# A change to a kernel

A Trainium2 kernel in Tile. Each change is traced through the code before it is run; then its result is given, and at the end why.

## The inputs

From the reference program:

~~~python
kernel_name = 'mk_flamingo_gated_d1_seqx_r8_77eb4d'
~~~

The reference program's inputs, by name, type and shape:

~~~text
x: float32 [8, 256, 128]
ctx_1024: float32 [8, 256, 128]
g_xattn: float32 [1]
g_ffn: float32 [1]
L0_xattn_Wq: float32 [128, 128]
L0_xattn_bq: float32 [128]
L0_xattn_Wk: float32 [128, 128]
L0_xattn_bk: float32 [128]
L0_xattn_Wv: float32 [128, 128]
L0_xattn_bv: float32 [128]
L0_xattn_Wo: float32 [128, 128]
L0_xattn_bo: float32 [128]
L0_ffn_Wqkv: float32 [6, 128, 3072]
L0_ffn_q_scale: float32 [6, 64]
L0_ffn_k_scale: float32 [6, 64]
L0_ffn_Wo: float32 [6, 1024, 128]
L0_ffn_ln_g: float32 [6, 128]
L0_ffn_ln_b: float32 [6, 128]
L0_ffn_W1: float32 [6, 128, 682]
L0_ffn_b1: float32 [6, 682]
L0_ffn_W2: float32 [6, 341, 128]
L0_ffn_b2: float32 [6, 128]
~~~

## The kernel

This version passes the check below. Parts that the changes do not touch are left out, as marked.

~~~python
from contextlib import ExitStack
import numpy as np
import concourse.bass as bass
import concourse.tile as tile
from concourse import mybir
from concourse.masks import make_identity
from concourse._compat import with_exitstack
F32 = mybir.dt.float32
BF16 = mybir.dt.bfloat16
I32 = mybir.dt.int32
AF = mybir.ActivationFunctionType
ALU = mybir.AluOpType
AX = mybir.AxisListType
PSUM = bass.MemoryType.PSUM
P = 128
B, T, D = 8, 256, 128
NT = T // P
XH, XD = 16, 8
DEPTH, HEADS, DH, WIN = 6, 16, 64, 32
INNER = HEADS * DH
NPAIR = HEADS // 2
FF = int(D * 4 * 2 / 3)
FCH = [(0, 128), (128, 128), (256, FF - 256)]
EPS = 1e-5
MASKED = -1e30
@with_exitstack
def tile_gated_block(ctx: ExitStack, tc: tile.TileContext, a: dict, out: bass.AP):
    nc = tc.nc
    const = ctx.enter_context(tc.tile_pool(name="const", bufs=1))
    state = ctx.enter_context(tc.tile_pool(name="state", bufs=1))
    wpool = ctx.enter_context(tc.tile_pool(name="weights", bufs=2))
    small = ctx.enter_context(tc.tile_pool(name="small", bufs=4))
    ident = const.tile([P, P], F32, name="ident")
    make_identity(nc, ident)
    ident_b = const.tile([P, P], BF16, name="ident_b")
    nc.vector.tensor_copy(ident_b, ident)
    half_neg = const.tile([P, 4], F32, name="half_neg")
    nc.gpsimd.memset(half_neg, -0.5)
    gate = {}
    for n in ("g_xattn", "g_ffn"):
        raw = const.tile([P, 1], F32, name=f"raw_{n}")
        nc.gpsimd.dma_start(raw, a[n].partition_broadcast(P))
        gate[n] = const.tile([P, 1], F32, name=f"tanh_{n}")
        nc.scalar.activation(gate[n], raw, AF.Tanh)
    def load_const(name, shape, src, dtype=F32):
        t = const.tile(shape, dtype, name=name)
        nc.gpsimd.dma_start(t, src)
        return t
    rope = {
        n: load_const(n, [P, NT, DH], a[n].rearrange("(t p) d -> p t d", p=P))
        for n in ("c_cos_q", "c_sin_q", "c_cos_k", "c_sin_k")
    }
    mask = load_const("mask", [P, WIN + P], a["c_mask"], BF16)
    mask_own = const.tile([P, 4, P], BF16, name="mask_own")
    mask_ext = const.tile([P, 3, WIN + P], BF16, name="mask_ext")
    for i in range(4):
        nc.vector.tensor_copy(mask_own[:, i, :], mask[:, WIN:])
    for i in range(3):
        nc.vector.tensor_copy(mask_ext[:, i, :], mask)
    qk_scale = {
        n: load_const(n, [P, DEPTH, DH], a[f"L0_ffn_{n}"].partition_broadcast(P))
        for n in ("q_scale", "k_scale")
    }
    with nc.allow_non_contiguous_dma(reason="small vectors onto partitions"):
        ln_g = load_const("ln_g", [P, DEPTH], a["L0_ffn_ln_g"].rearrange("l p -> p l"))
        ln_b = load_const("ln_b", [P, DEPTH], a["L0_ffn_ln_b"].rearrange("l p -> p l"))
        b2 = load_const("b2", [P, DEPTH], a["L0_ffn_b2"].rearrange("l p -> p l"))
        b1 = const.tile([P, 2, 3, DEPTH], F32, name="b1")
        for s in range(2):
            for c, (o, n) in enumerate(FCH):
                nc.gpsimd.dma_start(
                    b1[:n, s, c, :],
                    a["L0_ffn_b1"][:, s * FF + o : s * FF + o + n].rearrange("l p -> p l"),
                )
    x1 = [state.tile([P, NT, D], F32, name=f"x1_{b}") for b in range(B)]
# ... lines 76 to 94 stand in the diff
        for i, s in enumerate(srcs):
            stats = small.tile([P, 6], F32, tag="stats", name="stats")
            nc.vector.bn_stats(stats, s)
            nc.vector.bn_aggr(mv[:, i, :], stats)
        rstd = small.tile([P, n], F32, tag=f"rstd{tag}", name="rstd")
        nc.vector.tensor_scalar(rstd, mv[:, :, 1], EPS, None, ALU.add)
        nc.gpsimd.tensor_tensor(rstd, rstd, half_neg[:, :n], ALU.pow)
        for i, s in enumerate(srcs):
            nc.vector.tensor_scalar(
                dst[:, i, :], s, mv[:, i, 0:1], rstd[:, i : i + 1], ALU.subtract, ALU.mult
            )
    def load_layer(l):
        w = {}
        w["qkv"] = wpool.tile([P, 3 * INNER], F32, tag="qkv", name="w_qkv")
        for i in range(3):
            nc.sync.dma_start(
                w["qkv"][:, i * INNER : (i + 1) * INNER],
                a["L0_ffn_Wqkv"][l][:, i * INNER : (i + 1) * INNER],
            )
        w["o"] = wpool.tile([P, NPAIR, D], F32, tag="o", name="w_o")
        nc.sync.dma_start(w["o"], a["L0_ffn_Wo"][l].rearrange("(c p) d -> p c d", p=P))
        w["1"] = wpool.tile([P, 2 * FF], F32, tag="w1", name="w_1")
        nc.sync.dma_start(w["1"], a["L0_ffn_W1"][l])
        w["2"] = wpool.tile([P, 3, D], F32, tag="w2", name="w_2")
        for c, (o, n) in enumerate(FCH):
            nc.sync.dma_start(w["2"][:n, c, :], a["L0_ffn_W2"][l][o : o + n, :])
        for s in ("q", "k"):
            sc = qk_scale[f"{s}_scale"][:, l : l + 1, :]
            for n in ("cos", "sin"):
                w[n + s] = wpool.tile([P, NT, DH], F32, tag=n + s, name=n + s)
            nc.gpsimd.tensor_tensor(
                w["cos" + s], rope[f"c_cos_{s}"], sc.to_broadcast([P, NT, DH]), ALU.mult
            )
            for lo, hi in ((0, 32), (32, 0)):
                nc.gpsimd.tensor_tensor(
                    w["sin" + s][:, :, lo : lo + 32],
                    rope[f"c_sin_{s}"][:, :, lo : lo + 32],
                    sc[:, :, hi : hi + 32].to_broadcast([P, NT, 32]),
                    ALU.mult,
                )
        return w
    with ExitStack() as c1:
        xc = c1.enter_context(tc.tile_pool(name="x_const", bufs=1))
        io = c1.enter_context(tc.tile_pool(name="x_io", bufs=2))
        wk = c1.enter_context(tc.tile_pool(name="x_work", bufs=2))
        pp = c1.enter_context(tc.tile_pool(name="x_probs", bufs=10))
        ps_s = c1.enter_context(tc.tile_pool(name="x_ps_s", bufs=2, space=PSUM))
        ps_o = c1.enter_context(tc.tile_pool(name="x_ps_o", bufs=2, space=PSUM))
        ps_m = c1.enter_context(tc.tile_pool(name="x_ps_m", bufs=2, space=PSUM))
        w_nat = {}
        for n in ("Wq", "Wk", "Wv", "Wo"):
            w_nat[n] = xc.tile([P, D], F32, name=f"nat_{n}")
            nc.sync.dma_start(w_nat[n], a[f"L0_xattn_{n}"])
        bias_pad = {}
        for n in ("bq", "bk"):
            bias_pad[n] = xc.tile([P, 4], F32, name=f"pad_{n}")
            nc.vector.memset(bias_pad[n], 0.0)
            src = a[f"L0_xattn_{n}"].rearrange("(g j i) -> j i g", j=4, i=XD)
            for j in range(4):
                nc.gpsimd.dma_start(bias_pad[n][32 * j : 32 * j + XD, :], src[j])
        row8 = xc.tile([1, 4], F32, name="row8")
        nc.vector.memset(row8, 1.0)
        for j in range(4):
            nc.sync.dma_start(bias_pad["bk"][32 * j + XD : 32 * j + XD + 1, :], row8)
        bias_row = {}
        for n in ("bv", "bo"):
            bias_row[n] = xc.tile([P, D], F32, name=f"row_{n}")
            nc.gpsimd.dma_start(bias_row[n], a[f"L0_xattn_{n}"].partition_broadcast(P))
        w_t = {}
        for n in ("Wq", "Wk", "Wv", "Wo"):
            pt = ps_m.tile([P, D], F32, tag="m", name="pw")
            nc.tensor.transpose(pt, w_nat[n], ident)
            if n in ("Wq", "Wk"):
                w_t[n] = xc.tile([P, 4, 4, 32], F32, name=f"t_{n}")
                nc.vector.memset(w_t[n], 0.0)
                nc.vector.tensor_copy(
                    w_t[n][:, :, :, 0:XD], pt.rearrange("p (g j i) -> p g j i", g=4, j=4)
                )
            else:
                w_t[n] = xc.tile([P, D], F32, name=f"t_{n}")
                nc.vector.tensor_copy(w_t[n], pt)
        v_aug, nmaxp = [], []
        for i in range(2):
            v_aug.append(xc.tile([P, NT, XH, 32], F32, name=f"v_aug{i}"))
            nc.vector.memset(v_aug[i], 0.0)
            nc.vector.memset(v_aug[i][:, :, :, XD : XD + 1], 1.0)
            nmaxp.append(xc.tile([P, NT, 4, 4, 32], F32, name=f"nmaxp{i}"))
            nc.gpsimd.memset(nmaxp[i], 0.0)
        def cross(b):
            xin = io.tile([P, NT, D], F32, tag="xin", name="xin")
            cin = io.tile([P, NT, D], F32, tag="cin", name="cin")
            nc.sync.dma_start(xin, a["x"][b].rearrange("(t p) d -> p t d", p=P))
            nc.sync.dma_start(cin, a["ctx_1024"][b].rearrange("(t p) d -> p t d", p=P))
            y = wk.tile([P, NT, D], F32, tag="y", name="y")
            layer_norm(y, [xin[:, t, :] for t in range(NT)], "x")
            act_t = {}
            for n, src in (("y", y), ("c", cin)):
                pt = ps_m.tile([P, T], F32, tag="m", name="pt")
                for t in range(NT):
                    nc.tensor.transpose(pt[:, t * P : (t + 1) * P], src[:, t, :], ident)
                act_t[n] = wk.tile([P, T], F32, tag=f"{n}T", name=f"{n}T")
                nc.scalar.copy(act_t[n], pt)
            qT = wk.tile([P, 4, T], F32, tag="qT", name="qT")
            kT = wk.tile([P, 4, T], F32, tag="kT", name="kT")
            for g2 in range(2):
                for dst, wn, src, bias in (
                    (qT, "Wq", "y", "bq"),
                    (kT, "Wk", "c", "bk"),
                ):
                    pm = ps_m.tile([P, 2, T], F32, tag="m", name="pm")
                    for i in range(2):
                        g = 2 * g2 + i
                        nc.tensor.matmul(
                            pm[:, i, :],
# ... lines 209 to 213 left out
                    for i in range(2):
                        g = 2 * g2 + i
                        if dst is qT:
                            nc.vector.tensor_scalar(
                                qT[:, g, :], pm[:, i, :], bias_pad[bias][:, g : g + 1],
                                XD ** -0.5, ALU.add, ALU.mult,
                            )
                        else:
                            nc.vector.tensor_scalar(
                                kT[:, g, :], pm[:, i, :], bias_pad[bias][:, g : g + 1],
                                None, ALU.add,
                            )
            v = v_aug[b % 2]
            pm = ps_m.tile([P, NT, D], F32, tag="m", name="pv")
            for t in range(NT):
                nc.tensor.matmul(
                    pm[:, t, :], act_t["c"][:, t * P : (t + 1) * P], w_t["Wv"],
                    start=True, stop=True,
                )
            for t in range(NT):
                nc.vector.tensor_tensor(
                    v[:, t, :, :XD], pm[:, t, :].rearrange("p (h d) -> p h d", d=XD),
                    bias_row["bv"].rearrange("p (h d) -> p h d", d=XD), ALU.add,
                )
            nmax = nmaxp[b % 2]
            for t in range(NT):
                for g0 in (0, 2):
                    for j0 in (0, 2):
                        pss = ps_s.tile([P, 2, 2, T], F32, tag="s", name="pss")
                        for i in range(2):
                            for jj in range(2):
                                r0 = 32 * (j0 + jj)
                                nc.tensor.matmul(
                                    pss[:, jj, i, :],
                                    qT[r0 : r0 + 32, g0 + i, t * P : (t + 1) * P],
                                    kT[r0 : r0 + 32, g0 + i, :],
                                    start=True, stop=True,
                                )
                        nc.vector.tensor_reduce(
                            nmax[:, t, g0 : g0 + 2, j0 : j0 + 2, XD : XD + 1].rearrange(
                                "p g j o -> p j g o"
                            ),
                            pss, AX.X, ALU.max, negate=True,
                        )
                pn = ps_m.tile([P, 4, P], F32, tag="m", name="pn")
                for g in range(4):
                    nc.tensor.transpose(
                        pn[:, g, :], nmax[:, t, g].rearrange("p j i -> p (j i)"), ident
                    )
                q = qT[:, :, t * P : (t + 1) * P]
                nc.vector.tensor_tensor(q, pn, q, ALU.add)
            yield
            oT = wk.tile([P, 4, T], F32, tag="oT4", name="oT4")
            for g0 in (0, 2):
                prT = {}
                for kt in range(NT):
                    for j0 in (0, 2):
                        pss = ps_s.tile([P, 2, 2, T], F32, tag="s", name="pssT")
                        for i in range(2):
                            for jj in range(2):
                                r0 = 32 * (j0 + jj)
                                nc.tensor.matmul(
                                    pss[:, jj, i, :],
                                    kT[r0 : r0 + 32, g0 + i, kt * P : (kt + 1) * P],
                                    qT[r0 : r0 + 32, g0 + i, :],
                                    start=True, stop=True,
                                )
                        pr = pp.tile([P, 2, 2, T], F32, tag="pr", name="prT")
                        nc.scalar.activation(pr, pss, AF.Exp)
                        prT[kt, j0] = pr
                po = ps_o.tile([P, 2, T], F32, tag="o", name="po")
                for i in range(2):
                    for kt in range(NT):
                        for j in range(4):
                            nc.tensor.matmul(
                                po[32 * j : 32 * (j + 1), i, :],
                                v[:, kt, 4 * (g0 + i) + j, :],
                                prT[kt, j - j % 2][:, j % 2, i, :],
                                start=(kt == 0), stop=(kt == NT - 1),
                            )
                nc.scalar.copy(oT[:, g0 : g0 + 2, :], po)
            y2 = wk.tile([P, NT, D], F32, tag="y2", name="y2")
            for t in range(NT):
                po = ps_m.tile([P, XH, 32], F32, tag="m", name="pon")
                for g in range(4):
                    nc.tensor.transpose(
                        po[:, 4 * g : 4 * (g + 1), :].rearrange("p h i -> p (h i)"),
                        oT[:, g, t * P : (t + 1) * P], ident,
                    )
                rs = small.tile([P, XH, 1], F32, tag="x_rs", name="rs")
                nc.vector.reciprocal(rs, po[:, :, XD : XD + 1])
                o = wk.tile([P, XH, XD], F32, tag="o", name="o")
                nc.vector.tensor_tensor(
                    o, po[:, :, :XD], rs.to_broadcast([P, XH, XD]), ALU.mult
                )
                pt = ps_m.tile([P, P], F32, tag="m", name="pot")
                nc.tensor.transpose(pt, o.rearrange("p h d -> p (h d)"), ident)
                oTt = wk.tile([P, P], F32, tag="oT", name="oT")
                nc.scalar.copy(oTt, pt)
                pm = ps_m.tile([P, D], F32, tag="m", name="pout")
                nc.tensor.matmul(pm, oTt, w_t["Wo"], start=True, stop=True)
                att = wk.tile([P, D], F32, tag="att", name="att")
                nc.vector.tensor_tensor(att, pm, bias_row["bo"], ALU.add)
                nc.vector.scalar_tensor_tensor(
                    x1[b][:, t, :], att, gate["g_xattn"], xin[:, t, :], ALU.mult, ALU.add
                )
            layer_norm(y2, [x1[b][:, t, :] for t in range(NT)], "x")
            pt = ps_m.tile([P, T], F32, tag="m", name="pst")
            for t in range(NT):
                nc.tensor.transpose(pt[:, t * P : (t + 1) * P], y2[:, t, :], ident)
            nc.vector.tensor_copy(st[b][0:64, 0:T], pt[0:64, :])
            nc.vector.tensor_copy(st[b][64:128, 1 : T + 1], pt[64:128, :])
            yield
        seqs = [cross(b) for b in range(B)]
        for b in range(B + 1):
            if b < B:
                next(seqs[b])
            if b == 0:
                w = load_layer(0)
            if b > 0:
                next(seqs[b - 1])
    wk = ctx.enter_context(tc.tile_pool(name="work", bufs=2))
    tmp = ctx.enter_context(tc.tile_pool(name="tmp", bufs=2))
    pp = ctx.enter_context(tc.tile_pool(name="probs", bufs=3))
    ps_p = ctx.enter_context(tc.tile_pool(name="ps_p", bufs=2, space=PSUM))
    ps_s = ctx.enter_context(tc.tile_pool(name="ps_s", bufs=2, space=PSUM))
    ps_m = ctx.enter_context(tc.tile_pool(name="ps_m", bufs=2, space=PSUM))
# ... lines 341 to 346 stand in the diff
            if bias is None:
                nc.vector.tensor_tensor(s, pm[lo : lo + 64, :], s, ALU.add)
            else:
# ... lines 350 to 495 stand in the diff
                    for par in range(2):
                        h = 2 * pair + par
                        o = po[par * DH : (par + 1) * DH, c, :]
                        nc.tensor.matmul(
                            o[:, P:] if kt else o[:, : P + WIN],
                            v[:, kt, h * DH : (h + 1) * DH],
# ... lines 502 to 562 stand in the diff
            pt = ps_m.tile([P, NT, 64], F32, tag="m", name="pres")
            for t in range(NT):
                nc.tensor.transpose(
                    pt[:, t, :],
                    st[b][lo : lo + 64, t * P + c : (t + 1) * P + c],
                    ident[lo : lo + 64, lo : lo + 64],
                )
            nc.vector.scalar_tensor_tensor(
                res[:, :, lo : lo + 64], pt, gate["g_ffn"], x1[b][:, :, lo : lo + 64],
                ALU.mult, ALU.add,
            )
        nc.sync.dma_start(out[b].rearrange("(t p) d -> p t d", p=P), res)
def _constants():
    f = np.float32
    half = np.arange(0, DH, 2, dtype=f)
    inv_freq = f(1.0) / f(10000.0) ** (half / f(DH))
    t = np.arange(T, dtype=f)
    freqs = t[:, None] * inv_freq[None, :]
    freqs = np.concatenate([freqs, freqs], -1)
    base = (half + f(0.4 * DH)) / f(1.4 * DH)
    power = (t - f(T // 2)) / f(WIN // 2)
    scale = base[None, :] ** power[:, None]
    scale = np.concatenate([scale, scale], -1)
    cos, sin = np.cos(freqs), np.sin(freqs)
    sin = np.concatenate([-sin[:, : DH // 2], sin[:, DH // 2 :]], -1)
    qk = f(8.0)
    i, j = np.arange(P)[:, None], np.arange(P + WIN)[None, :] - WIN
    win = i // WIN * WIN
    seen = (j <= i) & (j >= i - WIN) & (j >= win - WIN)
    mask = np.where(seen, f(0.0), f(MASKED)).astype(mybir.dt.np(BF16))
    return {
        "c_cos_q": (cos * scale * qk).astype(f),
        "c_sin_q": (sin * scale * qk).astype(f),
        "c_cos_k": (cos / scale).astype(f),
        "c_sin_k": (sin / scale).astype(f),
        "c_mask": mask,
    }
def kernel(**inputs):
    import concourse.bacc as bacc
    from concourse.bass_utils import run_bass_kernel_spmd
    arrays = {n: np.ascontiguousarray(v) for n, v in inputs.items()}
    arrays.update(_constants())
    nc = bacc.Bacc("TRN2", target_bir_lowering=False, num_devices=1)
    aps = {
        n: nc.dram_tensor(f"in_{n}", v.shape, mybir.dt.from_np(v.dtype), kind="ExternalInput").ap()
        for n, v in arrays.items()
    }
    out = nc.dram_tensor("out", (B, T, D), F32, kind="ExternalOutput").ap()
    with tile.TileContext(nc) as tc:
        tile_gated_block(tc, aps, out)
    r = run_bass_kernel_spmd(nc, [{f"in_{n}": v for n, v in arrays.items()}], core_ids=[0])
    return r.results[0]["out"]
~~~

## The check

Each version is built for the chip and then run in the instruction-level simulator with its race detector on. The run must end, and the outputs must be finite and agree with the reference within bounds. A version can fail by a data race, a semaphore race, a deadlock, NaN or inf, wrong values, a read of memory that it has not written, or a refusal by the build. The simulator fills memory that was never written with NaN and refuses most reads of bytes that still belong to an earlier tile. Tile gives a tile its slot at its first write; tiles of one tag take their slots in the order in which the code first writes them, while other ready work may be reordered; a deadlock over slots is found when the kernel is built.

## Change 1, to the kernel above

~~~diff
--- before.py
+++ after.py
@@ -76,19 +76,6 @@
     st = [state.tile([P, T + 1], F32, name=f"st_{b}") for b in range(B)]
     for b in range(B):
         nc.gpsimd.memset(st[b][64:, 0:1], 0.0)
-    def inverse_sqrt(x, least):
-        x = x.rearrange("p i h -> p (i h)")
-        y = small.tile([P, 2 * HEADS], F32, tag="rn", name="rn")
-        t = small.tile([P, 2 * HEADS], F32, tag="rn_t", name="rn_t")
-        nc.vector.tensor_scalar(x, x, least, None, ALU.max)
-        yi = y.bitcast(I32)
-        nc.vector.tensor_scalar(yi, x.bitcast(I32), 1, None, ALU.logical_shift_right)
-        nc.vector.tensor_scalar(yi, yi, -1.0, float(0x5F3759DF), ALU.mult, ALU.add)
-        for _ in range(3):
-            nc.vector.tensor_tensor(t, x, y, ALU.mult)
-            nc.vector.scalar_tensor_tensor(t, t, -0.5, y, ALU.mult, ALU.mult)
-            nc.vector.scalar_tensor_tensor(y, t, 1.5, y, ALU.add, ALU.mult)
-        return y.rearrange("p (i h) -> p i h", i=2)
     def layer_norm(dst, srcs, tag):
         n = len(srcs)
         mv = small.tile([P, n, 2], F32, tag=f"mv{tag}", name="mv")
@@ -341,6 +328,20 @@
     prT0 = state.tile([P, HEADS, P + WIN], F32, name="prT0")
     prT1 = state.tile([P, HEADS, P], F32, name="prT1")
     nc.gpsimd.memset(prT0[: P - WIN, :, P:], 0.0)
+    GROUPS = [(0, 0, 4), (0, 4, 4), (1, 0, 3), (1, 3, 3), (1, 6, 2)]
+    def columns(t):
+        return {
+            2 * (g0 + i) + par: 2 * g0 + par * n + i
+            for gt, g0, n in GROUPS
+            if gt == t
+            for par in range(2)
+            for i in range(n)
+        }
+    col0, col1 = columns(0), columns(1)
+    SLOTS = 5
+    pieces = []
+    def at(k, time, fn, *args):
+        pieces.append((k * SLOTS + time, len(pieces), fn, args))
     def add_to_stream(b, pm, bias=None):
         for lo, c in ((0, 0), (64, 1)):
             s = st[b][lo : lo + 64, c : c + T]
@@ -350,146 +351,179 @@
                 nc.vector.scalar_tensor_tensor(
                     s, pm[lo : lo + 64, :], bias[lo : lo + 64, :], s, ALU.add, ALU.add
                 )
-    def project(b, t, w, qT, kT, v):
-        xs = st[b][:, t * P : (t + 1) * P]
-        ss = small.tile([P, 2, HEADS], F32, tag="ss", name="ss")
-        rot = []
-        for i, s in enumerate(("q", "k")):
-            sq = tmp.tile([P, HEADS, DH], F32, tag="sq", name="sq", bufs=1)
-            u = tmp.tile([P, HEADS, DH], F32, tag="u", name="u", bufs=3)
-            r = tmp.tile([P, HEADS, DH], F32, tag="r", name="r")
-            for c in range(2):
-                o = i * INNER + c * 512
-                hs = slice(c * 8, (c + 1) * 8)
-                pj = ps_p.tile([P, 8, DH], F32, tag="pj", name="pj")
-                nc.tensor.matmul(pj, xs, w["qkv"][:, o : o + 512], start=True, stop=True)
-                nc.scalar.activation(sq[:, hs, :], pj, AF.Square)
-                nc.vector.tensor_tensor(
-                    u[:, hs, :], pj, w["cos" + s][:, t : t + 1, :].to_broadcast([P, 8, DH]),
-                    ALU.mult,
-                )
-                swapped = pj.rearrange("p h (two d) -> p h two d", two=2)[:, :, ::-1, :]
-                nc.vector.tensor_tensor(
-                    r[:, hs, :].rearrange("p h (two d) -> p h two d", two=2), swapped,
-                    w["sin" + s][:, t : t + 1, :]
-                    .rearrange("p o (two d) -> p o two d", two=2)
-                    .to_broadcast([P, 8, 2, DH // 2]),
-                    ALU.mult,
-                )
-            nc.vector.tensor_reduce(ss[:, i, :], sq, AX.X, ALU.add)
-            nc.gpsimd.tensor_tensor(u, u, r, ALU.add)
-            rot.append(u)
-        for c in range(2):
-            o = 2 * INNER + c * 512
+    def sequence(k, l, b, weights):
+        c_ = {}
+        def project(c, half):
+            t, i, s = CHUNKS[c]
+            w = weights[l]
+            if half == 0:
+                c_["sq", c] = tmp.tile([P, HEADS, DH], F32, tag="sq", name="sq", bufs=1)
+                c_["u", c] = tmp.tile([P, HEADS, DH], F32, tag="u", name="u", bufs=5)
+                c_["r", c] = tmp.tile([P, HEADS, DH], F32, tag="r", name="r")
+            o = i * INNER + half * 512
+            pj = ps_p.tile([P, 8, DH], F32, tag="pj", name="pj")
+            c_["pj", c, half] = pj
+            nc.tensor.matmul(
+                pj, st[b][:, t * P : (t + 1) * P], w["qkv"][:, o : o + 512],
+                start=True, stop=True,
+            )
+        def square(c, half):
+            hs = slice(half * 8, (half + 1) * 8)
+            nc.scalar.activation(c_["sq", c][:, hs, :], c_["pj", c, half], AF.Square)
+        def rotate(c, half):
+            t, i, s = CHUNKS[c]
+            w = weights[l]
+            hs = slice(half * 8, (half + 1) * 8)
+            pj = c_.pop(("pj", c, half))
+            nc.vector.tensor_tensor(
+                c_["u", c][:, hs, :], pj,
+                w["cos" + s][:, t : t + 1, :].to_broadcast([P, 8, DH]), ALU.mult,
+            )
+            swapped = pj.rearrange("p h (two d) -> p h two d", two=2)[:, :, ::-1, :]
+            nc.vector.tensor_tensor(
+                c_["r", c][:, hs, :].rearrange("p h (two d) -> p h two d", two=2), swapped,
+                w["sin" + s][:, t : t + 1, :]
+                .rearrange("p o (two d) -> p o two d", two=2)
+                .to_broadcast([P, 8, 2, DH // 2]),
+                ALU.mult,
+            )
+        def squares_sum(c):
+            t, i, s = CHUNKS[c]
+            if c == 0:
+                c_["ss"] = small.tile([P, NT, 2, HEADS, 2], F32, tag="ss", name="ss")
+            nc.vector.tensor_reduce(c_["ss"][:, t, i, :, 0], c_.pop(("sq", c)), AX.X, ALU.add)
+        def rotate_add(c):
+            u = c_["u", c]
+            nc.gpsimd.tensor_tensor(u, u, c_.pop(("r", c)), ALU.add)
+        def norms():
+            ss = c_.pop("ss").rearrange("p t i h x -> p (t i h) x")[:, :, 0]
+            nc.scalar.activation(ss, ss, AF.Sqrt)
+            c_["nrm"] = ss
+        def norms_inverse():
+            ss = c_.pop("nrm")
+            nc.vector.tensor_scalar(ss, ss, 1e-12, None, ALU.max)
+            rn = small.tile([P, NT, 2, HEADS], F32, tag="rn", name="rn")
+            nc.vector.reciprocal(rn.rearrange("p t i h -> p (t i h)"), ss)
+            c_["rn"] = rn
+        def normalize(c):
+            t, i, s = CHUNKS[c]
+            u = c_["u", c]
+            rn = c_["rn"][:, t, i, :].unsqueeze(2).to_broadcast([P, HEADS, DH])
+            nc.gpsimd.tensor_tensor(u, u, rn, ALU.mult)
+        def qk_transpose(c, half):
+            uf = c_["u", c].rearrange("p h d -> p (h d)")
+            pt = ps_m.tile([P, 4, P], F32, tag="m", name="pqt")
+            for j in range(4):
+                cc = half * 4 + j
+                nc.tensor.transpose(pt[:, j, :], uf[:, cc * P : (cc + 1) * P], ident)
+            c_["pqt", c, half] = pt
+        def qk_evacuate(c, half):
+            t, i, s = CHUNKS[c]
+            n = s + "T"
+            if n not in c_:
+                c_[n] = wk.tile([P, NPAIR, T], F32, tag=n, name=n)
+            nc.scalar.copy(
+                c_[n][:, half * 4 : half * 4 + 4, t * P : (t + 1) * P], c_.pop(("pqt", c, half))
+            )
+        def v_project(t, half):
+            w = weights[l]
+            o = 2 * INNER + half * 512
             pj = ps_p.tile([P, 512], F32, tag="pj", name="pv")
-            nc.tensor.matmul(pj, xs, w["qkv"][:, o : o + 512], start=True, stop=True)
-            nc.scalar.copy(v[:, t, c * 512 : (c + 1) * 512], pj)
-        rn = inverse_sqrt(ss, 1e-24)
-        for i, (eng, dst) in enumerate(((nc.vector, qT), (nc.vector, kT))):
-            u = rot[i]
-            eng.tensor_tensor(
-                u, u, rn[:, i, :].unsqueeze(2).to_broadcast([P, HEADS, DH]), ALU.mult
-            )
-            uf = u.rearrange("p h d -> p (h d)")
-            for c4 in range(2):
-                pt = ps_m.tile([P, 4, P], F32, tag="m", name="pqt")
-                for c in range(4):
-                    cc = c4 * 4 + c
-                    nc.tensor.transpose(pt[:, c, :], uf[:, cc * P : (cc + 1) * P], ident)
-                nc.scalar.copy(dst[:, c4 * 4 : c4 * 4 + 4, t * P : (t + 1) * P], pt)
-    GROUPS = ([(0, 4), (4, 4)], [(0, 3), (3, 3), (6, 2)])
-    def columns(t):
-        return {
-            2 * (g0 + i) + par: 2 * g0 + par * n + i
-            for g0, n in GROUPS[t]
-            for par in range(2)
-            for i in range(n)
-        }
-    def attend(t, qT, kT):
-        nk = P if t == 0 else P + WIN
-        k0 = 0 if t == 0 else P - WIN
-        msk = mask_own if t == 0 else mask_ext
-        nmax = small.tile([P, HEADS], F32, tag="nmax", name="nmax")
-        sums = small.tile([P, HEADS], F32, tag="sums", name="sums")
-        rs = small.tile([P, HEADS], F32, tag="rs", name="rs")
-        def scores(g0, n):
-            sl = slice(2 * g0, 2 * g0 + 2 * n)
+            nc.tensor.matmul(
+                pj, st[b][:, t * P : (t + 1) * P], w["qkv"][:, o : o + 512],
+                start=True, stop=True,
+            )
+            c_["pv", t, half] = pj
+        def v_evacuate(t, half):
+            if "v" not in c_:
+                c_["v"] = wk.tile([P, NT, INNER], F32, tag="v", name="v")
+            nc.scalar.copy(c_["v"][:, t, half * 512 : (half + 1) * 512], c_.pop(("pv", t, half)))
+        def scores(g):
+            t, g0, n = GROUPS[g]
+            nk = P if t == 0 else P + WIN
+            k0 = 0 if t == 0 else P - WIN
+            msk = mask_own if t == 0 else mask_ext
+            if g in (0, 2):
+                for x in ("nmax", "sums", "rs"):
+                    c_[x, t] = small.tile([P, HEADS], F32, tag=x, name=x)
             pss = ps_s.tile([P, 2, 512], F32, tag="s", name="pss")
             pss = pss[:, :, : n * nk].rearrange("p a (h k) -> p a h k", k=nk)
+            c_["pss", g] = pss
             for par in range(2):
                 nc.tensor.matmul(pss[:, par], ident_b, msk[:, :n, :], start=True, stop=False)
             for i in range(n):
                 for par in range(2):
                     nc.tensor.matmul(
                         pss[:, par, i, :],
-                        qT[par * DH : (par + 1) * DH, g0 + i, t * P : (t + 1) * P],
-                        kT[par * DH : (par + 1) * DH, g0 + i, k0 : k0 + nk],
+                        c_["qT"][par * DH : (par + 1) * DH, g0 + i, t * P : (t + 1) * P],
+                        c_["kT"][par * DH : (par + 1) * DH, g0 + i, k0 : k0 + nk],
                         start=False,
                         stop=(i == n - 1),
                     )
+        def maxima(g):
+            t, g0, n = GROUPS[g]
             nc.vector.tensor_reduce(
-                nmax[:, sl].rearrange("p (a h) -> p a h", a=2), pss, AX.X, ALU.max, negate=True
-            )
+                c_["nmax", t][:, 2 * g0 : 2 * (g0 + n)].rearrange("p (a h) -> p a h", a=2),
+                c_["pss", g], AX.X, ALU.max, negate=True,
+            )
+        def exponentials(g):
+            t, g0, n = GROUPS[g]
+            nk = P if t == 0 else P + WIN
             pr = pp.tile([P, 8 * P], F32, tag="pr", name="pr")
             pr = pr[:, : 2 * n * nk].rearrange("p (c k) -> p c k", k=nk)
+            c_["pr", g] = pr
+            pss = c_.pop(("pss", g))
             for par in range(2):
                 for i in range(n):
                     c = par * n + i
+                    col = slice(2 * g0 + c, 2 * g0 + c + 1)
                     nc.scalar.activation(
                         pr[:, c, :], pss[:, par, i, :], AF.Exp,
-                        bias=nmax[:, 2 * g0 + c : 2 * g0 + c + 1],
-                        accum_out=sums[:, 2 * g0 + c : 2 * g0 + c + 1],
+                        bias=c_["nmax", t][:, col], accum_out=c_["sums", t][:, col],
                     )
-            nc.vector.reciprocal(rs[:, sl], sums[:, sl])
+        def sums_inverse(g):
+            t, g0, n = GROUPS[g]
+            sl = slice(2 * g0, 2 * (g0 + n))
+            nc.vector.reciprocal(c_["rs", t][:, sl], c_["sums", t][:, sl])
+        def divide(g):
+            t, g0, n = GROUPS[g]
+            nk = P if t == 0 else P + WIN
+            rs = c_["rs", t][:, 2 * g0 : 2 * (g0 + n)]
+            pr = c_["pr", g]
             nc.gpsimd.tensor_tensor(
-                pr, pr, rs[:, sl].unsqueeze(2).to_broadcast([P, 2 * n, nk]), ALU.mult
-            )
-            return pr
-        def transposed(g0, n, pr):
+                pr, pr, rs.unsqueeze(2).to_broadcast([P, 2 * n, nk]), ALU.mult
+            )
+        def p_transpose(g, par):
+            t, g0, n = GROUPS[g]
+            nk = P if t == 0 else P + WIN
+            pt = ps_m.tile([P, 4, P], F32, tag="m", name="ppt")
+            for i in range(n):
+                nc.tensor.transpose(pt[:, i, :], c_["pr", g][:, par * n + i, nk - P :], ident)
+            c_["ppt", g, par] = pt
+        def p_evacuate(g, par):
+            t, g0, n = GROUPS[g]
+            c0 = 2 * g0 + par * n
+            dst = prT1 if t else prT0
+            nc.vector.tensor_copy(dst[:, c0 : c0 + n, :P], c_.pop(("ppt", g, par))[:, :n, :])
+        def corners(g):
+            t, g0, n = GROUPS[g]
+            pr = c_["pr", g]
             for par in range(2):
-                c0 = 2 * g0 + par * n
-                pt = ps_m.tile([P, 4, P], F32, tag="m", name="ppt")
-                for i in range(n):
-                    nc.tensor.transpose(pt[:, i, :], pr[:, par * n + i, nk - P :], ident)
-                dst = prT1 if t else prT0
-                nc.vector.tensor_copy(dst[:, c0 : c0 + n, :P], pt[:, :n, :])
-            if t:
-                where = columns(0)
-                for par in range(2):
-                    for i in range(n):
-                        at = where[2 * (g0 + i) + par]
-                        if i and at == last + 1:
-                            run += 1
-                        else:
-                            if i:
-                                corner(par * n + i - run, last - run + 1, run, pr)
-                            run = 1
-                        last = at
-                    corner(par * n + n - run, last - run + 1, run, pr)
-        def corner(c, at, n, pr):
-            nc.vector.transpose(
-                prT0[P - WIN :, at : at + n, P:], pr[:WIN, c : c + n, :WIN]
-            )
-        pend = []
-        for g in GROUPS[t]:
-            pend.append((*g, scores(*g)))
-            if len(pend) > 1:
-                transposed(*pend.pop(0))
-        for p in pend:
-            transposed(*p)
-    def attention(b, w):
-        qT = wk.tile([P, NPAIR, T], F32, tag="qT", name="qT")
-        kT = wk.tile([P, NPAIR, T], F32, tag="kT", name="kT")
-        v = wk.tile([P, NT, INNER], F32, tag="v", name="v")
-        oT = wk.tile([P, NPAIR, T], F32, tag="oT", name="oT", bufs=1)
-        for t in range(NT):
-            project(b, t, w, qT, kT, v)
-        yield
-        for t in range(NT):
-            attend(t, qT, kT)
-        col0, col1 = columns(0), columns(1)
-        for c2 in range(NPAIR // 2):
+                where = [col0[2 * (g0 + i) + par] for i in range(n)]
+                i = 0
+                while i < n:
+                    m = 1
+                    while i + m < n and where[i + m] == where[i] + m:
+                        m += 1
+                    c = par * n + i
+                    nc.vector.transpose(
+                        prT0[P - WIN :, where[i] : where[i] + m, P:], pr[:WIN, c : c + m, :WIN]
+                    )
+                    i += m
+        def attend(c2):
             po = ps_m.tile([P, 2, T], F32, tag="m", name="po")
+            c_["po", c2] = po
+            v = c_["v"]
             for c in range(2):
                 pair = 2 * c2 + c
                 for kt in range(NT):
@@ -502,61 +536,156 @@
                             prT1[:, col1[h], :] if kt else prT0[:, col0[h], :],
                             start=(kt == 0), stop=(kt == NT - 1), skip_group_check=True,
                         )
-            nc.scalar.copy(oT[:, 2 * c2 : 2 * c2 + 2, :], po)
-        pm = ps_m.tile([P, T], F32, tag="m", name="pwo")
-        for c in range(NPAIR):
-            nc.tensor.matmul(
-                pm, w["o"][:, c, :], oT[:, c, :], start=(c == 0), stop=(c == NPAIR - 1)
-            )
-        add_to_stream(b, pm)
-        yield
-    def feed_forward(b0, l, w):
-        tiles = [(b0 + i, t) for i in range(2) for t in range(NT)]
-        n = len(tiles)
-        px = ps_m.tile([P, n, P], F32, tag="m", name="px")
-        for i, (b, t) in enumerate(tiles):
-            nc.tensor.transpose(px[:, i, :], st[b][:, t * P : (t + 1) * P], ident)
-        xn = wk.tile([P, n, D], F32, tag="xn", name="xn", bufs=1)
-        layer_norm(xn, [px[:, i, :] for i in range(n)], "f")
-        px = ps_m.tile([P, n, P], F32, tag="m", name="pxt")
-        for i in range(n):
-            nc.tensor.transpose(px[:, i, :], xn[:, i, :], ident)
-        xnT = wk.tile([P, n * P], F32, tag="xnT", name="xnT")
-        nc.vector.tensor_scalar(
-            xnT, px.rearrange("p n t -> p (n t)"), ln_g[:, l : l + 1], ln_b[:, l : l + 1],
-            ALU.mult, ALU.add,
-        )
-        hid = wk.tile([P, 3, n * P], F32, tag="hid", name="hid", bufs=1)
-        for c, (o, m) in enumerate(FCH):
-            ps = ps_s.tile([P, 2, n * P], F32, tag="s", name="pga")
-            pg, pa = ps[:, 0, :], ps[:, 1, :]
-            nc.tensor.matmul(
-                pg[:m], w["1"][:, FF + o : FF + o + m], xnT, start=True, stop=True
-            )
-            gl = tmp.tile([P, n * P], F32, tag="gl", name="gl")
-            nc.scalar.activation(gl[:m], pg[:m], AF.Gelu, bias=b1[:m, 1, c, l : l + 1])
-            nc.tensor.matmul(pa[:m], w["1"][:, o : o + m], xnT, start=True, stop=True)
-            nc.vector.scalar_tensor_tensor(
-                hid[:m, c, :], pa[:m], b1[:m, 0, c, l : l + 1], gl[:m], ALU.add, ALU.mult
-            )
-        pm = ps_m.tile([P, n * P], F32, tag="m", name="pw2")
-        for c, (o, m) in enumerate(FCH):
-            nc.tensor.matmul(
-                pm, w["2"][:m, c, :], hid[:m, c, :], start=(c == 0), stop=(c == 2)
-            )
-        for i in range(2):
-            add_to_stream(b0 + i, pm[:, i * T : (i + 1) * T], b2[:, l : l + 1])
+        def o_evacuate(c2):
+            if "oT" not in c_:
+                c_["oT"] = wk.tile([P, NPAIR, T], F32, tag="oT", name="oT", bufs=1)
+            nc.scalar.copy(c_["oT"][:, 2 * c2 : 2 * c2 + 2, :], c_.pop(("po", c2)))
+        def o_project():
+            pm = ps_m.tile([P, T], F32, tag="m", name="pwo")
+            c_["pwo"] = pm
+            for c in range(NPAIR):
+                nc.tensor.matmul(
+                    pm, weights[l]["o"][:, c, :], c_["oT"][:, c, :],
+                    start=(c == 0), stop=(c == NPAIR - 1),
+                )
+        def o_add():
+            add_to_stream(b, c_.pop("pwo"))
+        def f_transpose():
+            px = ps_p.tile([P, NT, P], F32, tag="pj", name="px")
+            c_["px"] = px
+            for t in range(NT):
+                nc.tensor.transpose(px[:, t, :], st[b][:, t * P : (t + 1) * P], ident)
+        def f_stats():
+            mv = small.tile([P, NT, 2], F32, tag="mvf", name="mv")
+            c_["mv"] = mv
+            for t in range(NT):
+                stats = small.tile([P, 6], F32, tag="stats", name="stats")
+                nc.vector.bn_stats(stats, c_["px"][:, t, :])
+                nc.vector.bn_aggr(mv[:, t, :], stats)
+            rstd = small.tile([P, NT], F32, tag="rstdf", name="rstd")
+            c_["rstd"] = rstd
+            nc.vector.tensor_scalar(rstd, mv[:, :, 1], EPS, None, ALU.add)
+            nc.gpsimd.tensor_tensor(rstd, rstd, half_neg[:, :NT], ALU.pow)
+        def f_norm():
+            xn = wk.tile([P, NT, D], F32, tag="xn", name="xn", bufs=1)
+            c_["xn"] = xn
+            px, mv, rstd = c_.pop("px"), c_.pop("mv"), c_.pop("rstd")
+            for t in range(NT):
+                nc.vector.tensor_scalar(
+                    xn[:, t, :], px[:, t, :], mv[:, t, 0:1], rstd[:, t : t + 1],
+                    ALU.subtract, ALU.mult,
+                )
+        def f_back():
+            px = ps_m.tile([P, NT, P], F32, tag="m", name="pxt")
+            c_["pxt"] = px
+            for t in range(NT):
+                nc.tensor.transpose(px[:, t, :], c_["xn"][:, t, :], ident)
+        def f_affine():
+            xnT = wk.tile([P, T], F32, tag="xnT", name="xnT")
+            c_["xnT"] = xnT
+            nc.vector.tensor_scalar(
+                xnT, c_.pop("pxt").rearrange("p n t -> p (n t)"),
+                ln_g[:, l : l + 1], ln_b[:, l : l + 1], ALU.mult, ALU.add,
+            )
+        def f_up():
+            w = weights[l]["1"]
+            pga = ps_s.tile([P, 4, T], F32, tag="s", name="pga")
+            pa = ps_m.tile([P, 2, T], F32, tag="m", name="pa")
+            c_["pg"] = [pga[:, 0, :], pga[:, 1, :], pga[:, 2, :]]
+            c_["pa"] = [pga[:, 3, :], pa[:, 0, :], pa[:, 1, :]]
+            for s, dst in ((1, c_["pg"]), (0, c_["pa"])):
+                for c, (o, m) in enumerate(FCH):
+                    nc.tensor.matmul(
+                        dst[c][:m], w[:, s * FF + o : s * FF + o + m], c_["xnT"],
+                        start=True, stop=True,
+                    )
+        def f_gelu():
+            gl = tmp.tile([P, 3, T], F32, tag="gl", name="gl", bufs=1)
+            c_["gl"] = gl
+            for c, (o, m) in enumerate(FCH):
+                nc.scalar.activation(
+                    gl[:m, c, :], c_["pg"][c][:m], AF.Gelu, bias=b1[:m, 1, c, l : l + 1]
+                )
+        def f_gate():
+            hid = wk.tile([P, 3, T], F32, tag="hid", name="hid", bufs=1)
+            c_["hid"] = hid
+            for c, (o, m) in enumerate(FCH):
+                nc.vector.scalar_tensor_tensor(
+                    hid[:m, c, :], c_["pa"][c][:m], b1[:m, 0, c, l : l + 1],
+                    c_["gl"][:m, c, :], ALU.add, ALU.mult,
+                )
+        def f_down():
+            pm = ps_m.tile([P, T], F32, tag="m", name="pw2")
+            c_["pw2"] = pm
+            for c, (o, m) in enumerate(FCH):
+                nc.tensor.matmul(
+                    pm, weights[l]["2"][:m, c, :], c_["hid"][:m, c, :],
+                    start=(c == 0), stop=(c == 2),
+                )
+        def f_add():
+            add_to_stream(b, c_.pop("pw2"), b2[:, l : l + 1])
+        CHUNKS = [(0, 1, "k"), (0, 0, "q"), (1, 1, "k"), (1, 0, "q")]
+        for c in range(4):
+            for half in range(2):
+                x = c + 0.3 * half
+                at(k, x, project, c, half)
+                at(k, x + 0.15, square, c, half)
+                at(k, x + 0.25, rotate, c, half)
+            at(k, c + 0.7, squares_sum, c)
+            at(k, c + 0.65, rotate_add, c)
+        at(k, 4.0, norms)
+        at(k, 4.1, norms_inverse)
+        for c in range(4):
+            x = 4.2 + 0.5 * c
+            at(k, x, normalize, c)
+            for half in range(2):
+                at(k, x + 0.4 + 0.1 * half, qk_transpose, c, half)
+                at(k, x + 0.5 + 0.1 * half, qk_evacuate, c, half)
+        A0 = 7.0
+        for t in range(NT):
+            for half in range(2):
+                x = A0 + 1.5 + t + 0.5 * half
+                at(k, x, v_project, t, half)
+                at(k, x + 0.15, v_evacuate, t, half)
+        for g in range(5):
+            x = A0 + g
+            at(k, x, scores, g)
+            at(k, x + 0.2, maxima, g)
+            at(k, x + 0.4, exponentials, g)
+            at(k, x + 0.9, sums_inverse, g)
+            at(k, x + 0.95, divide, g)
+            for par in range(2):
+                at(k, x + 1.35 + 0.12 * par, p_transpose, g, par)
+                at(k, x + 1.45 + 0.12 * par, p_evacuate, g, par)
+            if g >= 2:
+                at(k, x + 1.3, corners, g)
+        for c2, x in enumerate((3.7, 4.7, 4.85, 5.7)):
+            at(k, A0 + x, attend, c2)
+            at(k, A0 + x + 0.2, o_evacuate, c2)
+        at(k, A0 + 6.0, o_project)
+        at(k, A0 + 6.6, o_add)
+        F0 = 16.5
+        at(k, F0, f_transpose)
+        at(k, F0 + 0.2, f_stats)
+        at(k, F0 + 0.8, f_norm)
+        at(k, F0 + 1.0, f_back)
+        at(k, F0 + 1.2, f_affine)
+        at(k, F0 + 2.1, f_up)
+        at(k, F0 + 2.4, f_gelu)
+        at(k, F0 + 2.7, f_gate)
+        at(k, F0 + 3.1, f_down)
+        at(k, F0 + 3.3, f_add)
+    layers = {0: w}
+    def load(l):
+        layers[l] = load_layer(l)
     for l in range(DEPTH):
-        w_next = load_layer(l + 1) if l + 1 < DEPTH else None
-        seqs = [attention(b, w) for b in range(B)]
-        for b in range(B + 1):
-            if b < B:
-                next(seqs[b])
-            if b > 0:
-                next(seqs[b - 1])
-        for b0 in range(0, B, 2):
-            feed_forward(b0, l, w)
-        w = w_next
+        if l:
+            at((l - 1) * B, 17, load, l)
+        for b in range(B):
+            sequence(l * B + b, l, b, layers)
+    with tc.manual_schedule():
+        for _, _, fn, args in sorted(pieces, key=lambda p: p[:2]):
+            fn(*args)
     for b in range(B):
         res = wk.tile([P, NT, D], F32, tag="res", name="res")
         for lo, c in ((0, 0), (64, 1)):
~~~

### Trace

1. The hunks in order.
 - Hunk 1 drops `inverse_sqrt`, with tags `rn_t` and the old `rn`.
 - Hunk 2 adds the flat `GROUPS`, a new `columns`, and `at`, which records pieces with time `5k + time`.
 - Hunk 3 replaces `project`, `attend` and `attention` by pieces. `u` goes from 3 to 5 buffers, `ss` becomes [P,2,2,16,2], and norms use Sqrt, max and reciprocal.
 - Hunk 4 splits the feed-forward per sequence: `px` moves to `pj`, `pga` stays in `s`, two chunks of `pa` go to `m`, `gl` becomes one buffer. It adds the time table, `load(l)`, and sorted emission inside `tc.manual_schedule()`.

2. Emission order. The key is `p[:2]`, so equal times fall back to insertion, older k first. Pieces take k, l, b as arguments and `c_` is per call, so no late binding arises. `CHUNKS` is set before any piece runs. `weights[l]` is read at emission from `layers`.

3. Layer weights, 2 slots. Load l comes at 40(l-1)+17. Layer l-2 is last read by `f_down` of its b=7 at 40(l-2)+35+19.6 = 40(l-1)+14.6. That is before 17. The first use of layer l is at 40l. For l=1 the load is at 17 with only layer 0 resident. Closed.

4. Tag `m`, 2 slots. Does a third tile get its first write before one of two live tiles has its last read emitted? Folding times modulo 5:
 - qk: 4.6-4.7, 4.7-4.8, 0.1-0.2, 0.2-0.3, 0.6-0.7, 0.7-0.8, 1.1-1.2, 1.2-1.3.
 - ppt: 3.35-3.45, 3.47-3.57, and the same at 4, 0, 1, 2.
 - po: 0.7-0.9, 1.7-1.9, 1.85-2.05, 2.7-2.9.
 - pwo 3.0-3.6, pxt 2.5-2.7, pa 3.6-4.2, pw2 4.6-4.8.
 At 2.5: ppt and pxt, two. At 2.7: pxt and po, two. At 3.47: pwo and one ppt, two. At 3.6: pwo and pa, two, the last ppt having ended at 3.57.

5. Two places in step 4 depend on ties. At 4.7, pw2 is live, qk half 0 ends and half 1 starts. At 0.7, po starts as well. If rounding put transpose(half 1) before evacuate(half 0), three tiles would be live. For c=0: 4.2+0.4 rounds to 4.6000000000000005, and adding 0.1 rounds to 4.7; the evacuation is 4.2+0.5 = 4.7, the same double. For c=2: 5.2+0.4 gives 5.6000000000000005, +0.1 gives 5.7; 5.2+0.5 gives 5.7. Equal times stay equal after adding 5k, and half 0's evacuation was inserted before half 1's transpose. The attend at 10.7 may round to either side of this pair: before it, qk half 0 and po are live; after it, half 1 and po. Two in both cases.

6. Tag `pj`, 2 slots. Projects live c to c+0.25 and c+0.3 to c+0.55; v at 3.5, 4.0, 4.5, 0.0, each for 0.15; px 1.5-2.3. At 0.0: v and project. At 1.5: project until 1.55 and px. At 2.0: px and project, ended at 2.25 before the one at 2.3. At 3.5: project until 3.55 and v. Never three. This and step 4 count free slots, as the slot allocator draws from a free pool.

7. Tag `s`, 2 slots of two banks. Scores live g to g+0.4; pga 3.6-4.2 overlaps only the group at 4.0. The banks total 2·1 + 2·2 + 2·1 = 8. `pga` is 4·256·4 = 4096 bytes, `pa` 2048. In bank 1 of pga, `pg[2]` and `pa[0]` each use one start/stop matmul. The Trainium skill's PSUM page says `first_mm` clears bits, not data, so the finished neighbour survives.

8. SBUF tags.
 - `sq` (1): written c+0.15, read c+0.7, next c+1.15.
 - `u` (5): c0 0.25-4.7, c1 1.25-5.2, c2 2.25-5.7, c3 3.25-6.2; at most four live.
 - `r` (2): ends c+0.65.
 - `kT` 4.7-11.0, `qT` 5.2-11.0, `v` 8.65-12.7: two each.
 - `oT` (1): 10.9-13.0, next 15.9. `pr` (3): two live.
 - `gl` 18.9-19.2, `hid` 19.2-19.6, `xn` 17.3-17.5.
 - `ss` 0.7-4.1 and `rn` 4.1-5.7, in 4 buffers.

9. Shared `prT0`/`prT1`, one copy for all sequences. Could a piece read old columns?
 - Group 1 fills its `prT0` columns by 9.57.
 - Group 2 (pairs 0-2): corners 10.3, evacuation 10.57; attend(0), pairs 0-1, at 10.7.
 - Group 3 (pairs 3-5): by 11.57; attend(1) 11.7, attend(2) 11.85.
 - Group 4 (pairs 6-7): by 12.57; attend(3) 12.7.
 The next sequence first writes `prT0` at 13.45. The values belong to the right sequence. The corner runs use `col0` and break where columns jump; the zeroed part `prT0[:96, :, P:]` is left alone.

10. Stream `st[b]`. Projections read it at 0-3.3 and 8.5-10.0; `o_add` writes at 13.6; `f_transpose` reads at 16.5; `f_add` writes at 19.8; the next layer reads at 40. The order matches the old algorithm. Scores at 7.0 follow the last qk evacuation at 6.3. The last v evacuation, 10.15, precedes 10.7.

11. Norms. `squares_sum` writes only `[..., 0]` for each (t, i), four calls by 3.7. `norms` views `[P,64]` at stride 2 and reads only that lane, so the unwritten lane stays unread. Sqrt, then `max 1e-12`, then reciprocal matches the old clamp of 1e-24 on the square. `normalize` on GpSimd has SBUF operands only, and every gpsimd piece avoids PSUM.

12. Feed-forward. `FF` = 341, the last chunk is 85 rows; W1 columns `FF+o` still feed Gelu with `b1[...,1,...]`, and `o` the other half. `f_gate` has one PSUM tensor input. `gl` and `hid` are read only on `:m`.

13. Space in bytes per partition, padded to 32: const 8608, state 35072, weights 45440, small 4736, work 65536, tmp 4096+20480+8192+3072 = 35840, probs 12288. Sum 207520. The Trainium skill's SBUF page gives about 208 KiB usable. The margin is about 5,300, so it fits. The old total was 204960.

14. Weighing. No read precedes its producer and no tag exceeds its slots in emitted order. The riskiest access is transpose(half 1) into tag `m` at 4.7, beside live `pw2`; equal doubles and the insertion order of `at(k, x + 0.5 + 0.1 * half, qk_evacuate, c, half)` close it. What remains is how `manual_schedule` allots slots: strict rotation would block the second ppt behind pwo. The forecast is a pass.

Verdict before the run: it passes the check (chance of passing: 82 in 100).

### Result

The version passed the check.

## Why change 1 passed

A near version deadlocked:

~~~text
DeadlockException: Deadlock detected!
Tile w_qkv_6369 (needed by I-6370, InstDMACopy from kernel.py::97) is waiting for a slot of tag 'qkv' of pool 'weights' (bufs=2); all of that tag's slots are held by w_qkv_3211, w_qkv_337.
Tile ppt_3339 (needed by I-3340, InstMatmult from kernel.py::501) is waiting for a slot of tag 'm' of pool 'ps_m' (bufs=2); all of that tag's slots are held by pa_3321, pwo_3284.
If the tiles on a line above must be live at the same time, raise bufs= for their tag or give some of them another tag.
  line 740, in kernel: with tile.TileContext(nc) as tc:
~~~

From that version to this one:

~~~diff
--- before.py
+++ after.py
@@ -552,5 +552,5 @@
             add_to_stream(b, c_.pop("pwo"))
         def f_transpose():
-            px = ps_m.tile([P, NT, P], F32, tag="m", name="px")
+            px = ps_p.tile([P, NT, P], F32, tag="pj", name="px")
             c_["px"] = px
             for t in range(NT):
@@ -671,8 +671,8 @@
         at(k, F0 + 1.0, f_back)
         at(k, F0 + 1.2, f_affine)
-        at(k, F0 + 1.9, f_up)
+        at(k, F0 + 2.1, f_up)
         at(k, F0 + 2.4, f_gelu)
         at(k, F0 + 2.7, f_gate)
-        at(k, F0 + 3.0, f_down)
+        at(k, F0 + 3.1, f_down)
         at(k, F0 + 3.3, f_add)
     layers = {0: w}
~~~

The tightest place is tag `m` of `ps_m`, two slots, where the attention of two sequences meets the feed-forward of an earlier one: `pa` of sequence k, `pwo` of k+1 and the `ppt` tiles of k+2. Times modulo 5: `pwo` lives from 3.0 to `o_add` at 3.6. Group 0's two `ppt` tiles live 3.35-3.45 and 3.47-3.57. `pa` lives from `f_up` to `f_gate` at 4.2.

`at(k, F0 + 2.1, f_up)` gives 18.6, so 3.6. The second `ppt` is evacuated at 3.57, and `pa` then joins only `pwo`. With `F0 + 1.9`, `pa` starts at 3.4. It can take the first `ppt`'s slot after its evacuation, and then `ppt_3339` finds "all of that tag's slots are held by pa_3321, pwo_3284".

Likely cycle: `pwo` is freed by `o_add` on VectorE, written after the `p_evacuate` at 3.57, which waits for that `ppt`. `pa` is freed by `f_gate`, later still. The message gives the slot rule. The times and the written order come from the code. That each engine keeps this order under `manual_schedule` is inferred. The `w_qkv_6369` line is likely a consequence: layer slots are not released once the pieces stall.

Moving `px` to `pj` removes three `m` tiles at 1.85 (`px` and two `po`). The message does not name that crowding. Moving only one of the lines was not run.

On a chip. No chip run of this version is shown, and a pass in the simulator leaves that open.

The trace in hindsight. Step 4 decided it: "At 3.6: pwo and pa, two, the last ppt having ended at 3.57" is exactly the count that the near version breaks. The tile lifetimes recount, and so do the 8 PSUM banks and the 207520 bytes against about 208 KiB. Step 14 calls the 4.7 tie the riskiest access, while the near run shows the narrower place at 3.47 to 3.6. Its open doubt is settled by the pass: a strict rotation would give the second `ppt` the slot of `pwo`, whose release is written later, so slots are evidently taken as they become free. That doubt and the free-pool remark of step 6 rested on the allocator's behaviour, not on printed lines of the kernel.

To carry over. When a change interleaves pieces by a hand-written time table, fold the times by the period and count the live tiles of each tag at every first write. Where the count passes `bufs`, check whether the releasing read is written behind an instruction that waits for the new tile.
